# A change to a kernel

A Trainium2 kernel in raw Bass. Each change is traced through the code before it is run; then its result is given, and at the end why.

## The inputs

The reference program's inputs, by name, type and shape:

~~~text
L0_attn_x: float32 [8, 512, 128]
L0_attn_Wg: float32 [128, 128]
L0_attn_bg: float32 [128]
L0_attn_Wi: float32 [128, 128]
L0_attn_bi: float32 [128]
L0_attn_A: float32 [128]
L0_attn_Bp: float32 [128]
L0_attn_Cp: float32 [128]
L0_attn_Dp: float32 [128]
L0_attn_gamma: float32 [128]
L0_attn_beta: float32 [128]
L0_attn_Wfg: float32 [128, 128]
L0_attn_bfg: float32 [128]
L0_attn_Wfu: float32 [128, 128]
L0_attn_bfu: float32 [128]
L0_attn_Wfd: float32 [128, 128]
L0_attn_bfd: float32 [128]
L0_attn_Wo: float32 [128, 128]
L0_attn_bo: float32 [128]
L0_ffn_Wg: float32 [128, 12]
L0_ffn_Wup: float32 [12, 128, 512]
L0_ffn_bup: float32 [12, 512]
L0_ffn_Wdown: float32 [12, 512, 128]
L0_ffn_bdown: float32 [12, 128]
~~~

## The kernel

This version passes the check below. Parts that the changes do not touch are left out, as marked.

~~~python
from contextlib import ExitStack
import concourse.bass as bass
from concourse import mybir
F32 = mybir.dt.float32
BF16 = mybir.dt.bfloat16
U32 = mybir.dt.uint32
I32 = mybir.dt.int32
ALU = mybir.AluOpType
ACT = mybir.ActivationFunctionType
AX = mybir.AxisListType
P = 128
D = 128
HID = 512
C = HID // P
E = 12
EX = E + 1
K = 3
T = 4096
NH = 2
NT = T // P // NH
NQ = NT // 4
NTL = (K * NT * P + E * (P - 1)) // P
NG = (NTL + 3) // 4
CAP = NT * P + P
# ... lines 25 to 31 stand in the diff
RSQRT_SEED = float(0x5F3759DF)
COUNTS = "worked out on the chip from counts of at most a half's tokens"
NPH = 4
TILES = [(n, n % 2, k) for n in range(NPH) for k in range(NTL)]
# ... lines 36 to 78 stand in the diff
        return NG * n + k // 4 + 1
    if k == NTL - 1 and n + 1 < NPH:
        return NG * (n + 1)
    return None
def ring():
    used, last, n = {}, {}, 0
# ... lines 85 to 95 left out
        for step in SLOTS["P"][i]:
# ... lines 97 to 101 left out
class Tick:
    def __init__(self, sem):
        self.sem, self.n = sem, 0
    def on(self, i):
        i.then_inc(self.sem, 1)
        self.n += 1
        return self.n
def macaron_kernel(nc, a, out):
    with ExitStack() as ctx:
        def sb(name, shape, dt=F32):
            return ctx.enter_context(nc.sbuf_tensor(name, shape, dt))
        def sem(name):
            return ctx.enter_context(nc.semaphore(name))
        psum = [ctx.enter_context(nc.psum_tensor(f"ps{i}", [P, 512], F32)) for i in range(8)]
        HB, YB = psum[0:2], psum[2:4]
        xs = [nc.dram_tensor(f"xs{h}", [ROWS, DX[h]], F32, kind="Internal").ap() for h in range(NH)]
        ys = [nc.dram_tensor(f"ys{h}", [NTL * P, D], F32, kind="Internal").ap() for h in range(NH)]
        yk = nc.dram_tensor("yk", [K * NT * P, D], F32, kind="Internal").ap()
        WU = [sb(f"WU{i}", [P, HID]) for i in range(NW)]
        WD = sb("WD", [P, E, HID])
        BU = sb("BU", [P, E * C])
        BD = sb("BD", [P, E * D])
        X = sb("X", [P, NH * NT, D])
        XN = [sb(f"XN{h}", [P, NT, DX[h]]) for h in range(NH)]
# ... lines 126 to 133 left out
        ioei, ioe = sb("ioei", [P, EX], I32), sb("ioe", [P, EX])
        capi, cap = sb("capi", [P, EX], I32), sb("cap", [P, EX])
        ioci, ioc = sb("ioci", [P, NT], I32), sb("ioc", [P, NT])
        iotli, iotl = sb("iotli", [P, NTL], I32), sb("iotl", [P, NTL])
        toki = sb("toki", [P, NT], I32)
        gl = sb("gl", [P, 1])
        one = sb("one", [P, EX])
        pad = sb("pad", [P, DX[1]])
# ... lines 142 to 146 left out
        st6 = [sb(f"st6{c}", [P, 4, 6]) for c in range(NQ)]
        mv = [sb(f"mv{c}", [P, 4, 2]) for c in range(NQ)]
        v1, nr, na, nb = ([sb(f"{n}{c}", [P, 4]) for c in range(NQ)] for n in ("v1", "nr", "na", "nb"))
        IX = [sb(f"IX{c}", [P, 4, 8], U32) for c in range(NQ)]
        WHO = [sb(f"WHO{c}", [P, 4, K]) for c in range(NQ)]
        OH4 = sb("OH4", [P, NQ, K, 4, E], BF16)
        OH = [OH4[:, c] for c in range(NQ)]
        M = [sb(f"M{c}", [P, 4, E], BF16) for c in range(NQ)]
        SLF4, SLD4 = sb("SLF4", [P, NQ, K, 4]), sb("SLD4", [P, NQ, K, 4])
        tk4 = sb("tk4", [P, NQ, K, 4, E])
        SY = [sb(f"SY{h}", [P, NQ, K, 4], U32) for h in range(NH)]
        M01, SL2, tk = sb("M01", [P, 4, E]), sb("SL2", [P, 4, E]), sb("tk", [P, K, 4, E])
        V = [sb(f"V{h}", [P, NT, 8]) for h in range(NH)]
        dV, eV = sb("dV", [P, NT, K]), sb("eV", [P, NT, K])
        sV, rV = sb("sV", [P, NT]), sb("rV", [P, NT])
        WK = [sb(f"WK{h}", [P, NT, K]) for h in range(NH)]
# ... lines 163 to 169 stand in the diff
        eP = [sb(f"eP{n}", [1, E], U32) for n in range(NPH)]
        xl = [sb(f"xl{i}", [P, 4, DX[1]]) for i in range(NXL)]
        xT = [sb(f"xT{i}", [P, 512]) for i in range(2)]
        hT = [sb(f"hT{i}", [P, HID]) for i in range(3)]
        Ys = [sb(f"Ys{i}", [P, 4, D]) for i in range(NYS)]
        eq, dk = sb("eq", [P, 4, 2]), sb("dk", [P, 4])
        row = [sb(f"row{i}", [P, 4], U32) for i in range(NROW)]
        YG = sb("YG", [P, NT, K, D])
        s_x = [sem(f"s_x{i}") for i in range(NH * NQ)]
        s_wg, s_v, s_bur, s_bor, s_b3, s_wdn, s_bd = (sem(n) for n in (
            "s_wg", "s_v", "s_bur", "s_bor", "s_b3", "s_wdn", "s_bd"))
# ... lines 181 to 188 stand in the diff
        s_xl = [sem(f"s_xl{i}") for i in range(NXL)]
# ... lines 190 to 198 stand in the diff
        s_fy = [sem(f"s_fy{q}") for q in range(NQ)]
        xv = a["x"].rearrange("b s d -> (b s) d").rearrange("(t p) d -> p t d", p=P)
        ov = out.rearrange("b s d -> (b s) d").rearrange("(t p) d -> p t d", p=P)
        wup = a["ffn_Wup"].rearrange("e p n -> (e p) n")
# ... lines 203 to 215 left out
        def table(e, t, g, top):
            return nc.values_load_multi_w_load_instructions(
                t[0:1, 4 * g:4 * g + size(g)], engines=(e.engine,), min_val=0, max_val=top,
                skip_runtime_bounds_check_because=COUNTS)[1]
# ... lines 220 to 226 stand in the diff
            e.dma_start(wgate[:], a["ffn_Wg"]).then_inc(s_wg, 16)
            for q in range(1, NQ):
                load_x(q)
            e.dma_start(bur[:], a["ffn_bup"].rearrange("e (c d) -> (e c) d", d=P)).then_inc(s_bur, 16)
# ... lines 231 to 243 left out
            for h in range(NH):
                e.dma_start(xs[h][E * CAP:ROWS, :], pad[:, 0:DX[h]]).then_inc(s_pad[h], 16)
# ... lines 246 to 248 left out
            def load_w(i):
                n, h, k = TILES[i]
                if k % 4 == 0:
                    e.wait_ge(s_tab, n + 1)
                    for j, v in enumerate(table(e, eD[n], k // 4, D * (E - 1))):
                        w_at[j] = v
                if i >= NW:
                    e.wait_ge(s_up, i - NW + 1)
                e.dma_start(WU[i % NW][:], wup[bass.ds(w_at[k % 4], P), :]).then_inc(s_w[i % NW], 16)
            def load_rows(m):
                n, g = m // NG, m % NG
                h = n % 2
                e.wait_ge(s_tab, n + 1)
                at = table(e, eR[n], g, ROWS - P)
                e.wait_ge(s_sc[h], 16 * K * NT * (n // 2 + 1))
                e.wait_ge(s_pad[h], 16 * (1 + E * (n // 2 + 1)))
                if m >= NXL:
                    e.wait_ge(s_xp, m - NXL + 1)
                if m >= 3 * NG + NXL:
# ... lines 268 to 319 stand in the diff
                e.wait_ge(s_cb[q], 3)
                for k in range(K):
                    src = yk.rearrange("(k t p) d -> k p t d", k=K, p=P)[k]
                    e.dma_start(YG[:, 4 * q:4 * q + 4, k, :], src[:, 4 * q:4 * q + 4, :]).then_inc(s_fy[q], 16)
            e.wait_ge(s_fin, 4)
# ... lines 325 to 327 left out
            e.wait_ge(s_fin, 5)
# ... lines 329 to 331 left out
            e.wait_ge(s_fin, 6)
            store(7)
            e.wait_ge(s_out, 16 * NH * NQ)
        @block.gpsimd
        def _(e):
# ... lines 337 to 345 left out
            e.iota(toki[:], [[P, NT]], base=0, channel_multiplier=1).then_inc(s_iota, 1)
# ... lines 347 to 352 left out
            def scatter_x(h, q, p):
                r = 4 * (2 * p + h) + q
                e.wait_ge(s_xn, r + 1)
                e.wait_ge(s_sx, r + 1)
                if p:
                    e.wait_ge(s_xp, NG * (h + 1))
                for j in range(4):
                    for k in range(K):
                        e.indirect_dma_start(
# ... lines 362 to 379 stand in the diff
                e.wait_ge(s_Y, i + 1)
                e.wait_ge(s_row, g + 1)
                e.indirect_dma_start(
                    yk, bass.IndirectOffsetOnAxis(row[g % NROW][:, k % 4:k % 4 + 1], 0),
                    Ys[(3 * NG + g) % NYS][:, k % 4, :], None,
                    bounds_check=K * NT * P - 1, oob_is_err=False).then_inc(s_yk[(3 * NG + g) % NYS], 16)
            for i in range(-1, 3 * NTL):
                for kind, h, q, p in SLOTS["G"][i]:
                    if kind == "K":
# ... lines 389 to 398 stand in the diff
            wd_at = {}
            def bank(step, u=0):
                b, before = USED[step][u]
                if before:
# ... lines 403 to 408 left out
            def side(step):
                kind, h, q, p = step
                r, c = 4 * (2 * p + h) + q + 1, 4 * h + q + 1
                xrq = [XN[h][:, 4 * q + j, 0:D] for j in range(4)]
                if kind == "T":
                    e.wait_ge(s_xn, r)
                    turn4(bank(step), xrq).then_inc(s_tp, 1)
                elif kind == "L":
                    e.wait_ge(s_te, r)
# ... lines 418 to 420 left out
                    i.then_inc(s_lg, 1)
                elif kind == "K":
                    e.wait_ge(s_m, r)
# ... lines 424 to 461 left out
            def turn_x(m):
                n, g = m // NG, m % NG
                ps = bank(("X", m, 0, 0))
                e.wait_ge(s_xl[m % NXL], landed(m))
                for j in range(size(g)):
                    i = e.transpose(ps[:, j * P:(j + 1) * P], xl[m % NXL][:, j, 0:D], ident[:])
                i.then_inc(s_xp, 1)
                e.wait_ge(s_tab, n + 1)
                for j, v in enumerate(table(e, eW[n], g, HID * (E - 1))):
                    wd_at[(m, j)] = v
            def up(i):
                n, h, k = TILES[i]
                m, j = NG * n + k // 4, k % 4
                e.wait_ge(s_w[i % NW], 16 * (i // NW + 1))
                e.wait_ge(s_xh, m + 1)
                if i >= 2:
                    e.wait_ge(s_h, i - 1)
                for c in range(C):
                    x = e.matmul(HB[i % 2][:, c * P:(c + 1) * P], WU[i % NW][:, c * P:(c + 1) * P],
                                 xT[m % 2][:, j * P:(j + 1) * P], start=True, stop=True)
                x.then_inc(s_up, 1)
            def down(i):
                n, h, k = TILES[i]
                r = wd_at.pop((NG * n + k // 4, k % 4))
                e.wait_ge(s_h, i + 1)
                if i >= 2:
                    e.wait_ge(s_Y, i - 1)
                for c in range(C):
                    x = e.matmul(YB[i % 2][:, 0:D], hT[i % 3][:, c * P:(c + 1) * P], WDf[:, bass.ds(r + c * P, P)],
                                 start=(c == 0), stop=(c == C - 1))
                x.then_inc(s_dn, 1)
            e.wait_ge(s_id, 1)
            e.wait_ge(s_bur, 16)
            e.transpose(bank(("B", 0, 0, 0))[:, 0:E * C], bur[:], ident[0:E * C, 0:E * C]).then_inc(s_but, 1)
            e.wait_ge(s_lt, 1)
            e.wait_ge(s_wg, 16)
            for step in SLOTS["P"][-1]:
                side(step)
            turn_x(0)
# ... lines 501 to 516 stand in the diff
                e.matmul(psum[4 + x][:], ident[:], X[:, 4 * g:4 * g + 4, :].rearrange("p t d -> p (t d)"),
                         start=True, stop=False)
                for k in range(K):
# ... lines 520 to 524 left out
        def _(e):
            b_at = {}
            def side(step):
                kind, h, q, p = step
                r, c = 4 * (2 * p + h) + q + 1, 4 * h + q + 1
                xrq = [XN[h][:, 4 * q + j, 0:D] for j in range(4)]
                ps = [psum[b] for b, _ in USED.get(step, [])]
                if kind == "T":
                    e.wait_ge(s_tp, r)
                    e.activation(sT[q][:], ps[0][:], ACT.Copy).then_inc(s_te, 1)
                elif kind == "G":
                    e.wait_ge(s_l1, c)
                    e.wait_ge(s_sc[h], 16 * K * NT)
                    for j in range(4):
# ... lines 539 to 544 stand in the diff
                elif kind in ("A2", "A5"):
                    e.wait_ge(*((s_g2, c) if kind == "A2" else (s_g5, c)))
                    half, whole = (bgh, vec["bg"]) if kind == "A2" else (bfgh, vec["bfg"])
                    e.wait_ge(s_ac, 1)
                    e.activation(tg[q][:], ps[0][:], ACT.Tanh, bias=half[:, 0:1], scale=0.5)
                    e.activation(ag[q][:], ps[0][:], ACT.Identity, bias=whole[:, 0:1]).then_inc(
                        s_a2 if kind == "A2" else s_a5, 1)
                elif kind == "A3":
                    e.wait_ge(s_l3, c)
                    for j in range(4):
                        i = e.activation(xrq[j], ps[0][:, j * P:(j + 1) * P], ACT.Identity, bias=na[q][:, j:j + 1],
                                         scale=nr[q][:, j:j + 1])
                    i.then_inc(s_n3, 1)
# ... lines 558 to 561 left out
                elif kind == "A6":
                    e.wait_ge(s_p6, c)
                    e.activation(sT[q][:], ps[0][:], ACT.Identity, bias=vec["bfd"][:, 0:1], scale=0.5).then_inc(s_e6, 1)
                elif kind == "Z":
                    n = 2 * p + h
                    e.wait_ge(s_dV, n + 1)
                    e.activation(eV[:], dV[:], ACT.Exp).then_inc(s_eV, 1)
                    e.activation(gl[:], gl[:], ACT.Gelu)
            def turn_x(m):
                n, g = m // NG, m % NG
                w = size(g) * P
                e.wait_ge(s_tab, n + 1)
                for j, v in enumerate(table(e, eB[n], g, C * (E - 1))):
                    b_at[(m, j)] = v
                e.wait_ge(s_xp, m + 1)
                if m >= 2:
                    n2, g2 = (m - 2) // NG, (m - 2) % NG
                    e.wait_ge(s_up, NTL * n2 + 4 * g2 + size(g2))
                e.activation(xT[m % 2][:, 0:w], psum[USED[("X", m, 0, 0)][0][0]][:, 0:w], ACT.Copy).then_inc(s_xh, 1)
            def gelu(i):
# ... lines 582 to 586 left out
                for c in range(C):
                    x = e.activation(hT[i % 3][:, c * P:(c + 1) * P], HB[i % 2][:, c * P:(c + 1) * P], ACT.Gelu,
                                     bias=BU[:, bass.ds(b + c, 1)])
                x.then_inc(s_h, 1)
            e.wait_ge(s_but, 1)
            e.activation(BU[:], psum[USED[("B", 0, 0, 0)][0][0]][:, 0:E * C], ACT.Copy).then_inc(s_bu, 1)
            for step in SLOTS["A"][-1]:
                side(step)
            turn_x(0)
# ... lines 596 to 601 stand in the diff
                    side(step)
            for x, q in enumerate((0, 2)):
                e.wait_ge(s_fy[q], 16 * K)
# ... lines 605 to 609 left out
            for x, q in enumerate((0, 2)):
                g = NQ + q
                e.wait_ge(s_fp, x + 1)
                e.activation(X[:, 4 * g:4 * g + 4, :].rearrange("p t d -> p (t d)"), psum[4 + x][:], ACT.Copy
                             ).then_inc(s_fe, 1)
        @block.vector
# ... lines 616 to 625 stand in the diff
                dv.on(i)
                e.wait_ge(s_dv, dv.n)
                dv.on(e.tensor_scalar(v1[q][:], mv[q][:, :, 1], eps, None, ALU.add))
                e.wait_ge(s_dv, dv.n)
                dv.on(e.tensor_scalar(nr[q][:].bitcast(I32), v1[q][:].bitcast(I32), -0.5, RSQRT_SEED, ALU.mult, ALU.add))
                e.wait_ge(s_dv, dv.n)
                dv.on(e.tensor_tensor(na[q][:], v1[q][:], nr[q][:], ALU.mult))
                for n in range(3):
                    e.wait_ge(s_dv, dv.n)
                    dv.on(e.scalar_tensor_tensor(nb[q][:], na[q][:], -0.5, nr[q][:], ALU.mult, ALU.mult))
                    e.wait_ge(s_dv, dv.n)
                    if n < 2:
# ... lines 638 to 659 stand in the diff
                g = 4 * h + q
                xq = [X[:, 4 * g + j, :] for j in range(4)]
                ps = [psum[b] for b, _ in USED.get(step, [])]
                who = XN[1][:, 4 * q:4 * q + 4, D:D + K] if h else WHO[q][:]
                if kind == "N":
                    if p == 0:
# ... lines 666 to 676 stand in the diff
                    e.wait_ge(s_lg, r)
                    if p:
                        e.wait_ge(s_sc[h], 16 * K * NT)
# ... lines 680 to 697 left out
                    e.tensor_tensor(M[q][:], M01[:], OH[q][:, 2, :, :], ALU.add).then_inc(s_m, 1)
                elif kind == "K":
                    ct = ps[0]
                    before = cap[:, 0:E] if q == 0 else RC[h][:, (q - 1) % 2, :]
                    e.wait_ge(s_ct, r)
                    if p:
                        e.wait_ge(s_sc[h], 16 * K * NT)
# ... lines 705 to 709 left out
                    dv.on(e.tensor_tensor(
                        tk[:, :, :, :].rearrange("p k t e -> p k (t e)"),
                        OH[q][:, :, :, :].rearrange("p k t e -> p k (t e)"),
                        SL2[:, :, :].rearrange("p t e -> p (t e)").rearrange("p (o n) -> p o n", o=1).to_broadcast(
                            [P, K, 4 * E]), ALU.mult))
                    e.wait_ge(s_dv, dv.n)
# ... lines 716 to 726 stand in the diff
                    e.wait_ge(s_a2, c)
                    e.scalar_tensor_tensor(ag[q][:], i2[:], vec["bi"][:, 0:1], ag[q][:], ALU.add, ALU.mult).then_inc(s_c1, 1)
                    e.wait_ge(s_c1, c)
                    dv.on(e.scalar_tensor_tensor(tg[q][:], tg[q][:], 1.0, ag[q][:], ALU.add, ALU.mult))
                elif kind == "C2":
                    e.wait_ge(s_dv, dv.n)
                    dv.on(e.tensor_tensor_scan(sT[q][:], vec["A"][:, 0:1].to_broadcast([P, 512]), tg[q][:], 0.0,
                                               ALU.mult, ALU.add))
                    dv.on(e.tensor_scalar(ag[q][:], tg[q][:], cD[:, 0:1], None, ALU.mult))
                    e.wait_ge(s_dv, dv.n)
                    e.scalar_tensor_tensor(sT[q][:], sT[q][:], cB[:, 0:1], ag[q][:], ALU.mult, ALU.add).then_inc(s_c2, 1)
# ... lines 738 to 745 stand in the diff
                    e.wait_ge(s_a5, c)
                    dv.on(e.scalar_tensor_tensor(ag[q][:], i5[:], vec["bfu"][:, 0:1], ag[q][:], ALU.add, ALU.mult))
                    e.wait_ge(s_dv, dv.n)
                    e.scalar_tensor_tensor(tg[q][:], tg[q][:], 1.0, ag[q][:], ALU.add, ALU.mult).then_inc(s_u5, 1)
                elif kind == "A7":
# ... lines 751 to 820 stand in the diff
                if n == 3:
                    e.wait_ge(s_xl[m % NXL], landed(m))
                    dv.on(e.tensor_tensor(
                        eq[:, 0:k, :], xl[m % NXL][:, 0:k, D + 1:D + K],
                        EF[n][:, 4 * g:4 * g + k].rearrange("p (j o) -> p j o", o=1).to_broadcast([P, k, 2]), ALU.is_equal))
                    e.wait_ge(s_dv, dv.n)
                    dv.on(e.scalar_tensor_tensor(dk[:, 0:k], eq[:, 0:k, 1], 2.0, eq[:, 0:k, 0], ALU.mult, ALU.add))
                    e.wait_ge(s_dv, dv.n)
                    if g >= NROW:
                        e.wait_ge(*stored(m - NROW))
                    e.scalar_tensor_tensor(row[g % NROW][:, 0:k], dk[:, 0:k], float(NT * P), xl[m % NXL][:, 0:k, DX[1] - 1],
                                           ALU.mult, ALU.add).then_inc(s_row, 1)
                for j, v in enumerate(table(e, eD[n], g, D * (E - 1))):
                    bd_at[(m, j)] = v
            def bias_down(i):
                n, h, k = TILES[i]
                e.wait_ge(s_dn, i + 1)
                m = NG * n + k // 4
                if k % 4 == 0 and m >= NYS:
                    e.wait_ge(*stored(m - NYS))
                e.tensor_tensor(Ys[m % NYS][:, k % 4, :], YB[i % 2][:, 0:D], BD[:, bass.ds(bd_at.pop((m, k % 4)), D)],
                                ALU.add).then_inc(s_Y, 1)
# ... lines 843 to 847 left out
            e.memset(pad[:, DX[1] - 1:DX[1]], OUTSIDE).then_inc(s_cst, 1)
# ... lines 849 to 855 left out
            for n in range(3):
                e.tensor_copy(bob[n][:], bor[n][:]).then_inc(s_bp, 1)
                e.wait_ge(s_bp, 2 * n + 1)
                if n < 2:
                    e.tensor_tensor(bor[n + 1][:], bor[n][:], bob[n][:], ALU.subtract).then_inc(s_bp, 1)
# ... lines 861 to 866 left out
            e.tensor_scalar(cD[:], vec["Dp"][:], 0.5, None, ALU.mult)
            dv.on(e.tensor_tensor(bc[:], vec["Bp"][:], vec["Cp"][:], ALU.mult))
            e.wait_ge(s_dv, dv.n)
# ... lines 870 to 879 stand in the diff
            for q in (1, 3):
                g = NQ + q
                e.wait_ge(s_fy[q], 16 * K)
                for k in range(K):
                    for j in range(4):
# ... lines 885 to 888 left out
                        if k == K - 1 and j == 3:
                            i.then_inc(s_fin, 1)
# ... lines 891 to 911 left out
~~~

## The check

Each version is built for the chip and then run in the instruction-level simulator with its race detector on. The run must end, and the outputs must be finite and agree with the reference within bounds. A version can fail by a data race, a semaphore race, a deadlock, NaN or inf, wrong values, a read of memory that it has not written, or a refusal by the build. The simulator fills memory that was never written with NaN and refuses most reads of bytes that still belong to an earlier tile.

## Change 1, to the kernel above

~~~diff
--- before.py
+++ after.py
@@ -25,7 +25,7 @@
 ROWS = E * CAP + P
 DX = (D, D + 4)
 OUTSIDE = 1.0e5
-NW = 4
+NW = 6
 NXL = 3
 NYS = 6
 NROW = 7
@@ -36,43 +36,57 @@
 NI = len(TILES)
 def size(g):
     return min(4, NTL - 4 * g)
-FIRST = [("V", "N", 0), ("PA", "T", 0), ("V", "N", 1), ("PV", "L", 0), ("PA", "T", 1), ("PVG", "K", 0), ("V", "N", 2),
-         ("PV", "L", 1), ("PA", "T", 2), ("PVG", "K", 1), ("V", "N", 3), ("PV", "L", 2), ("PA", "T", 3),
+FIRST = [("VA", "N", 0), ("PA", "T", 0), ("VA", "N", 1), ("PV", "L", 0), ("PA", "T", 1), ("PVG", "K", 0), ("VA", "N", 2),
+         ("PV", "L", 1), ("PA", "T", 2), ("PVG", "K", 1), ("VA", "N", 3), ("PV", "L", 2), ("PA", "T", 3),
          ("PVG", "K", 2), ("PV", "L", 3), ("PVG", "K", 3)]
-ROUTE = [("V", "N", 0), ("PA", "T", 1), ("PV", "L", 3), ("PVG", "K", 5)]
-CHAIN = [("G", "Y", 0), ("V", "G0", 0), ("V", "G1", 1), ("V", "G2", 2), ("V", "S1", 3), ("A", "G", 4), ("PA", "A1", 5),
-         ("PA", "A2", 6), ("V", "C1", 7), ("V", "C2", 8), ("P", "A3", 9), ("V", "S3", 9), ("A", "A3", 10),
-         ("PA", "A4", 11), ("PA", "A5", 12), ("V", "U5", 13), ("PA", "A6", 14), ("PV", "A7", 15), ("V", "N", 16),
-         ("PA", "T", 18), ("PV", "L", 19), ("PVG", "K", 21)]
-CHAIN_AT = (9, 16, 23, 30)
-TABLE_AT = (42, 53, 53)
-FINAL_AT = (14, 28, 42)
+ROUTE = [("V", "N", 0), ("V", "N'", 1), ("A", "N", 2), ("PA", "T", 3), ("PV", "L", 4), ("PVG", "K", 6)]
+ROUTE_AT = (2, 9, 16, 23)
+CHAIN = [("V", "G0", -4), ("V", "G1", -3), ("V", "G2", -1), ("V", "G3", 0), ("V", "S1", 1), ("A", "G", 2), ("PA", "A1", 3),
+         ("PA", "A2", 4), ("V", "C1", 5), ("V", "C2", 6), ("P", "A3", 7), ("V", "S3", 7), ("V", "S3'", 8), ("A", "A3", 9),
+         ("PA", "A4", 10), ("PA", "A5", 11), ("V", "U5", 12), ("PA", "A6", 13), ("PV", "A7", 14), ("V", "N", 15),
+         ("V", "N'", 16), ("A", "N", 17), ("PA", "T", 18), ("PV", "L", 19), ("PVG", "K", 20)]
+CHAIN_AT = (14, 20, 26, 32)
+TABLES = [("V", "Z0", 0), ("A", "Z", 1), ("V", "Z1", 1), ("V", "Z2", 2), ("V", "Z3", 3), ("V", "Z4", 4)]
+TABLES_AT = (30, 53, 53)
+FINAL_AT = tuple(10 + (17 * t) // 4 for t in range(NT))
 def schedule():
-    slots = {x: {i: [] for i in range(-1, NI + 3)} for x in "PAVGS"}
+    slots = {x: {i: [] for i in range(-1, NI)} for x in "PAVGS"}
     def put(engines, i, kind, h, q, p):
         for x in engines:
             slots[x][i].append((kind, h, q, p))
+    def tables(i, h, p):
+        for engines, kind, at in TABLES:
+            put(engines, i + at, kind, h, 0, p)
+        for x in range(E // 2):
+            put("S", min(i + 1 + x, NTL * (2 * p + h) - 4), "P", h, x, p)
     for engines, kind, q in FIRST:
         put(engines, -1, kind, 0, q, 0)
-    put("VAS", -1, "Z", 0, 0, 0)
+        if kind == "N":
+            put("V", -1, "N'", 0, q, 0)
+    for engines, kind, _ in TABLES:
+        put(engines, -1, kind, 0, 0, 0)
+    for x in range(E // 2):
+        put("S", -1, "P", 0, x, 0)
     for q in range(NQ):
         for engines, kind, at in ROUTE:
-            put(engines, 4 + 9 * q + at, kind, 1, q, 0)
-    put("VAS", TABLE_AT[0], "Z", 1, 0, 0)
+            put(engines, ROUTE_AT[q] + at, kind, 1, q, 0)
+    tables(TABLES_AT[0], 1, 0)
     for n in (1, 2):
         h = n - 1
         for q in range(NQ):
-            put("G", NTL * n + 4, "Y", h, q, 0)
-            for engines, kind, at in CHAIN[1:]:
+            put("G", NTL * n, "Y", h, q, 0)
+        for q in range(NQ):
+            for engines, kind, at in CHAIN:
                 put(engines, NTL * n + CHAIN_AT[q] + at, kind, h, q, 1)
-        put("VAS", NTL * n + TABLE_AT[n], "Z", h, 0, 1)
-    for q in range(NQ):
-        at = NTL * 3 + FINAL_AT[q] if q < 3 else NI + 2
-        for k in range(K):
-            put("V", at, f"F{k}", 0, q, 1)
+        tables(NTL * n + TABLES_AT[n], h, 1)
+    for t in range(NT):
+        put("V", NTL * 3 + min(FINAL_AT[t], NTL - 1), f"F{t % 4}", 0, t // 4, 1)
     return slots
 SLOTS = schedule()
 RING = {"T": 1, "L": 1, "K": 1, "A1": 1, "A2": 2, "A3": 1, "A4": 1, "A5": 2, "A6": 1, "A7": 1}
+def downs(i):
+    k = TILES[i][2]
+    return [i - 2, i - 1, i] if k == NTL - 1 else [i - 2] if k >= 2 else []
 def next_group(i):
     n, _, k = TILES[i]
     if k % 4 == 0 and k // 4 + 1 < NG:
@@ -163,7 +177,7 @@
         SX = [sb(f"SX{h}", [P, K, NT], U32) for h in range(NH)]
         RC = [sb(f"RC{h}", [P, 2, E]) for h in range(NH)]
         cnt, nte, end, base, dlt = (sb(n, [P, EX]) for n in ("cnt", "nte", "end", "base", "dlt"))
-        gt, ge = sb("gt", [P, E, NT]), sb("ge", [P, NTL, EX])
+        gt, ge, stp = sb("gt", [P, E, NT]), sb("ge", [P, NTL, E]), sb("stp", [P, E])
         ei, RF, RR = sb("ei", [P, NTL]), sb("RF", [1, NTL]), sb("RR", [1, NTL])
         EF = [sb(f"EF{n}", [P, NTL]) for n in range(NPH)]
         eB, eD, eW, eR = ([sb(f"{x}{n}", [1, NTL], U32) for n in range(NPH)] for x in ("eB", "eD", "eW", "eR"))
@@ -181,8 +195,8 @@
         s_dv, s_pool = sem("s_dv"), sem("s_pool")
         s_iota, s_id, s_lt, s_cst, s_bp, s_ac, s_but, s_bu = (sem(n) for n in (
             "s_iota", "s_id", "s_lt", "s_cst", "s_bp", "s_ac", "s_but", "s_bu"))
-        s_xn, s_tp, s_te, s_lg, s_m, s_ct, s_sx, s_tab, s_dV, s_eV, s_sy = (sem(n) for n in (
-            "s_xn", "s_tp", "s_te", "s_lg", "s_m", "s_ct", "s_sx", "s_tab", "s_dV", "s_eV", "s_sy"))
+        s_xn, s_tp, s_te, s_lg, s_m, s_ct, s_sx, s_tab, s_dV, s_eV, s_sy, s_ep = (sem(n) for n in (
+            "s_xn", "s_tp", "s_te", "s_lg", "s_m", "s_ct", "s_sx", "s_tab", "s_dV", "s_eV", "s_sy", "s_ep"))
         s_sc = [sem(f"s_sc{h}") for h in range(NH)]
         s_pad = [sem(f"s_pad{h}") for h in range(NH)]
         s_w = [sem(f"s_w{i}") for i in range(NW)]
@@ -190,9 +204,10 @@
         s_xp, s_xh, s_row, s_up, s_h, s_dn, s_Y = (sem(n) for n in (
             "s_xp", "s_xh", "s_row", "s_up", "s_h", "s_dn", "s_Y"))
         s_ys, s_yk = ([sem(f"{n}{i}") for i in range(NYS)] for n in ("s_ys", "s_yk"))
-        s_yg, s_cb = ([sem(f"{n}{q}") for q in range(NQ)] for n in ("s_yg", "s_cb"))
-        s_l1, s_n1, s_t1, s_e1, s_g2, s_i2, s_a2, s_c1, s_c2, s_t3, s_l3, s_n3 = (sem(n) for n in (
-            "s_l1", "s_n1", "s_t1", "s_e1", "s_g2", "s_i2", "s_a2", "s_c1", "s_c2", "s_t3", "s_l3", "s_n3"))
+        s_yg = [sem(f"s_yg{t}") for t in range(NT)]
+        s_cb = [sem(f"s_cb{q}") for q in range(NQ)]
+        s_l1, s_l2, s_n1, s_t1, s_e1, s_g2, s_i2, s_a2, s_c1, s_c2, s_t3, s_l3, s_n3 = (sem(n) for n in (
+            "s_l1", "s_l2", "s_n1", "s_t1", "s_e1", "s_g2", "s_i2", "s_a2", "s_c1", "s_c2", "s_t3", "s_l3", "s_n3"))
         s_t4, s_e4, s_g5, s_i5, s_a5, s_u5, s_p6, s_e6, s_p7, s_X = (sem(n) for n in (
             "s_t4", "s_e4", "s_g5", "s_i5", "s_a5", "s_u5", "s_p6", "s_e6", "s_p7", "s_X"))
         s_fin, s_out, s_fs, s_fp, s_fe = (sem(n) for n in ("s_fin", "s_out", "s_fs", "s_fp", "s_fe"))
@@ -220,7 +235,7 @@
         block = ctx.enter_context(nc.Block())
         @block.sync
         def _(e):
-            w_at = {}
+            w_at, pad_at = {}, {}
             def load_x(q):
                 e.dma_start(X[:, 4 * q:4 * q + 4, :], xv[:, 4 * q:4 * q + 4, :]).then_inc(s_x[q], 16)
             load_x(0)
@@ -268,52 +283,51 @@
                     e.wait_ge(s_row, g - NXL + 1)
                 for j in range(size(g)):
                     e.dma_start(xl[m % NXL][:, j, 0:DX[h]], xs[h][bass.ds(at[j], P), :]).then_inc(s_xl[m % NXL], 16)
-            def pads(h, p):
+            def pads(h, x, p):
                 n = 2 * p + h
-                e.wait_ge(s_tab, n + 1)
-                _, at = nc.values_load_multi_w_load_instructions(
-                    eP[n][0:1, :], engines=(e.engine,), min_val=0, max_val=E * CAP - P,
-                    skip_runtime_bounds_check_because=COUNTS)
+                if x % 2 == 0:
+                    e.wait_ge(s_ep, n + 1)
+                    _, at = nc.values_load_multi_w_load_instructions(
+                        eP[n][0:1, 2 * x:2 * x + 4], engines=(e.engine,), min_val=0, max_val=E * CAP - P,
+                        skip_runtime_bounds_check_because=COUNTS)
+                    for j in range(4):
+                        pad_at[j] = at[j]
                 if p:
                     e.wait_ge(s_xp, NG * (h + 1))
-                for x in range(E):
-                    e.dma_start(xs[h][bass.ds(at[x], P), :], pad[:, 0:DX[h]]).then_inc(s_pad[h], 16)
+                for j in (0, 1):
+                    e.dma_start(xs[h][bass.ds(pad_at[2 * (x % 2) + j], P), :], pad[:, 0:DX[h]]).then_inc(s_pad[h], 16)
             def store_y(m):
                 n, g = m // NG, m % NG
                 if n == 2 and g == 0:
-                    for q in range(NQ):
-                        e.wait_ge(s_yg[q], 16 * 4 * K)
+                    for t in range(NT):
+                        e.wait_ge(s_yg[t], 16 * K)
                 e.wait_ge(s_Y, NTL * n + 4 * g + size(g))
                 e.dma_start(ys[n % 2].rearrange("(j p) d -> p j d", p=P)[:, 4 * g:4 * g + size(g), :],
                             Ys[m % NYS][:, 0:size(g), :]).then_inc(s_ys[m % NYS], 16)
             def store(g):
                 e.dma_start(ov[:, 4 * g:4 * g + 4, :], X[:, 4 * g:4 * g + 4, :]).then_inc(s_out, 16)
-            pads(0, 0)
-            load_w(0)
-            load_w(1)
+            for step in SLOTS["S"][-1]:
+                pads(*step[1:])
+            for i in range(4):
+                load_w(i)
             load_rows(0)
             load_rows(1)
             for i, (n, h, k) in enumerate(TILES):
-                for kind, sh, q, p in SLOTS["S"][i]:
-                    if kind == "Z":
-                        pads(sh, p)
-                if n == 3 and k in FINAL_AT and k != FINAL_AT[0]:
-                    q = FINAL_AT.index(k)
-                    e.wait_ge(s_fin, q)
-                    store(q - 1)
+                for step in SLOTS["S"][i]:
+                    pads(*step[1:])
+                for q in range(1, NQ):
+                    if n == 3 and k == min(FINAL_AT[4 * q], NTL - 1):
+                        e.wait_ge(s_fin, q)
+                        store(q - 1)
                 m = NG * n + k // 4
                 if k % 4 == 0 and k // 4 + 2 < NG:
                     load_rows(m + 2)
+                if i + 4 < NI:
+                    load_w(i + 4)
+                if n < 3 and k % 4 == 2 and 1 <= k // 4 < NG - 1:
+                    store_y(m - 1)
                 if n + 1 < NPH and k in (NTL - 3, NTL - 2):
                     load_rows(NG * (n + 1) + k - (NTL - 3))
-                if i + 2 < NI:
-                    load_w(i + 2)
-                if 3 <= i < 3 * NTL + 3:
-                    n3, h3, k3 = TILES[i - 3]
-                    if k3 % 4 == 3 or k3 == NTL - 1:
-                        store_y(NG * n3 + k3 // 4)
-            e.wait_ge(s_fin, 3)
-            store(2)
             for m in range(4 * NG - NYS, 4 * NG):
                 e.wait_ge(*stored(m))
             for q in range(NQ):
@@ -362,18 +376,17 @@
                             xs[h], bass.IndirectOffsetOnAxis(SX[h][:, k, 4 * q + j:4 * q + j + 1], 0),
                             XN[h][:, 4 * q + j, :], None, bounds_check=E * CAP - 1, oob_is_err=False
                         ).then_inc(s_sc[h], 16)
-            def gather_y(n, t):
+            def gather_y(n, t, k):
                 h, q = n % 2, t // 4
-                if t == 0:
+                if t == 0 and k == 0:
                     e.wait_ge(s_sy, n + 1)
                     for m in range(NG * (n + 1) - NYS, NG * (n + 1)):
                         e.wait_ge(*stored(m))
-                if n and t % 4 == 0:
+                if n and t % 4 == 0 and k == 0:
                     e.wait_ge(s_cb[q], n)
-                for k in range(K):
-                    e.indirect_dma_start(
-                        YG[:, t, k, :], None, ys[h], bass.IndirectOffsetOnAxis(SY[h][:, q, k, t % 4:t % 4 + 1], 0),
-                        bounds_check=NTL * P - 1, oob_is_err=False).then_inc(s_yg[q], 16)
+                e.indirect_dma_start(
+                    YG[:, t, k, :], None, ys[h], bass.IndirectOffsetOnAxis(SY[h][:, q, k, t % 4:t % 4 + 1], 0),
+                    bounds_check=NTL * P - 1, oob_is_err=False).then_inc(s_yg[t], 16)
             def scatter_y(i):
                 n, h, k = TILES[i]
                 g = k // 4
@@ -389,10 +402,14 @@
                         scatter_x(h, q, p)
                     elif kind == "Y":
                         for t in range(4 * q, 4 * q + 4):
-                            gather_y(h, t)
+                            for k in range(K):
+                                gather_y(h, t, k)
             for x in range(NTL):
-                for t in range((x * 6) // 17, min(NT, (x * 6 + 6) // 17)):
-                    gather_y(2, t)
+                if x < K * NT:
+                    gather_y(2, x // K, x % K)
+                if x >= 3:
+                    scatter_y(3 * NTL + x - 3)
+            for x in range(NTL - 3, NTL):
                 scatter_y(3 * NTL + x)
         @block.tensor
         def _(e):
@@ -501,16 +518,14 @@
             e.wait_ge(s_b3, 48)
             e.wait_ge(s_wdn, 16 * E)
             e.wait_ge(s_v, 16 * (len(vec) + len(wat)))
-            for i in range(NI + 2):
-                if i < NI:
-                    up(i)
-                if i >= 2:
-                    down(i - 2)
-                if i < NI:
-                    if next_group(i) is not None:
-                        turn_x(next_group(i))
-                    for step in SLOTS["P"][i]:
-                        side(step)
+            for i in range(NI):
+                up(i)
+                for x in downs(i):
+                    down(x)
+                if next_group(i) is not None:
+                    turn_x(next_group(i))
+                for step in SLOTS["P"][i]:
+                    side(step)
             for x, q in enumerate((0, 2)):
                 g = NQ + q
                 e.wait_ge(*drained(LAST[x]))
@@ -539,6 +554,14 @@
                         i = e.activation(xrq[j], X[:, 16 * h + 4 * q + j, :], ACT.Identity, bias=na[q][:, j:j + 1],
                                          scale=nr[q][:, j:j + 1])
                     i.then_inc(s_n1, 1)
+                elif kind == "N":
+                    e.wait_ge(s_l2, r)
+                    if p:
+                        e.wait_ge(s_sc[h], 16 * K * NT)
+                    for j in range(4):
+                        i = e.activation(xrq[j], X[:, 16 * h + 4 * q + j, :], ACT.Identity, bias=na[q][:, j:j + 1],
+                                         scale=nr[q][:, j:j + 1])
+                    i.then_inc(s_xn, 1)
                 elif kind == "A1":
                     e.wait_ge(s_t1, c)
                     e.activation(sT[q][:], ps[0][:], ACT.Copy).then_inc(s_e1, 1)
@@ -596,6 +619,12 @@
             e.wait_ge(s_bu, 1)
             for i in range(NI):
                 gelu(i)
+                n, h, k = TILES[i]
+                if k == NTL - 1 and n < 3:
+                    for g in (NG - 2, NG - 1):
+                        e.wait_ge(s_Y, NTL * n + 4 * g + size(g))
+                        e.dma_start(ys[n % 2].rearrange("(j p) d -> p j d", p=P)[:, 4 * g:4 * g + size(g), :],
+                                    Ys[(NG * n + g) % NYS][:, 0:size(g), :]).then_inc(s_ys[(NG * n + g) % NYS], 16)
                 if next_group(i) is not None:
                     turn_x(next_group(i))
                 for step in SLOTS["A"][i]:
@@ -616,10 +645,9 @@
         def _(e):
             dv = Tick(s_dv)
             bd_at = {}
-            def stats(q, src, eps):
-                for j in range(4):
-                    i = e.bn_stats(st6[q][:, j, :], src[j])
-                dv.on(i)
+            def stat(q, j, src):
+                dv.on(e.bn_stats(st6[q][:, j, :], src))
+            def norm(q, eps, s):
                 e.wait_ge(s_dv, dv.n)
                 for j in range(4):
                     i = e.bn_aggr(mv[q][:, j, :], st6[q][:, j, :])
@@ -638,22 +666,19 @@
                         dv.on(e.scalar_tensor_tensor(na[q][:], nb[q][:], 1.5, na[q][:], ALU.add, ALU.mult))
                     dv.on(e.scalar_tensor_tensor(nr[q][:], nb[q][:], 1.5, nr[q][:], ALU.add, ALU.mult))
                 e.wait_ge(s_dv, dv.n)
-            def combine(n, q, k):
-                h = n % 2
-                g = 4 * h + q
-                if k == 0:
-                    e.wait_ge(s_yg[q], 16 * 4 * K * (n + 1))
-                e.wait_ge(s_dv, dv.n)
-                for j in range(4):
-                    i = e.scalar_tensor_tensor(X[:, 4 * g + j, :], YG[:, 4 * q + j, k, :], WK[h][:, 4 * q + j, k:k + 1],
-                                               X[:, 4 * g + j, :], ALU.mult, ALU.add)
-                    if j < 3:
+                e.scalar_tensor_tensor(na[q][:], mv[q][:, :, 0], -1.0, nr[q][:], ALU.mult, ALU.mult).then_inc(s, 1)
+            def combine(n, t):
+                h, q = n % 2, t // 4
+                x = X[:, NT * h + t, :]
+                e.wait_ge(s_yg[t], 16 * K * (n + 1))
+                for k in range(K):
+                    i = e.scalar_tensor_tensor(x, YG[:, t, k, :], WK[h][:, t, k:k + 1], x, ALU.mult, ALU.add)
+                    if k == K - 1 and t % 4 == 3:
+                        i.then_inc(s_cb[q], 1)
+                        e.wait_ge(s_cb[q], n + 1)
+                    else:
                         dv.on(i)
-                i.then_inc(s_cb[q] if k == K - 1 else s_dv, 1)
-                if k == K - 1:
-                    e.wait_ge(s_cb[q], n + 1)
-                else:
-                    dv.n += 1
+                        e.wait_ge(s_dv, dv.n)
             def side(step):
                 kind, h, q, p = step
                 r, c = 4 * (2 * p + h) + q + 1, 4 * h + q + 1
@@ -666,11 +691,10 @@
                         e.wait_ge(s_x[g], 16)
                     else:
                         e.wait_ge(s_X, c)
-                    stats(q, xq, 1e-5)
-                    for j in range(4):
-                        i = e.tensor_scalar(XN[h][:, 4 * q + j, 0:D], xq[j], mv[q][:, j, 0:1], nr[q][:, j:j + 1],
-                                            ALU.subtract, ALU.mult)
-                    i.then_inc(s_xn, 1)
+                    for j in range(4):
+                        stat(q, j, xq[j])
+                elif kind == "N'":
+                    norm(q, 1e-5, s_l2)
                 elif kind == "L":
                     lg = ps[0]
                     v = V[h][:, 4 * q:4 * q + 4, :]
@@ -716,11 +740,12 @@
                     dv.on(e.tensor_reduce(SLF4[:, q], tk[:], AX.X, ALU.add))
                     e.wait_ge(s_dv, dv.n)
                     e.tensor_copy(SX[h][:, :, 4 * q:4 * q + 4], SLF4[:, q]).then_inc(s_sx, 1)
-                elif kind in ("G0", "G1", "G2"):
-                    combine(h, q, int(kind[1]))
+                elif kind in ("G0", "G1", "G2", "G3"):
+                    j = int(kind[1])
+                    combine(h, 4 * q + j)
+                    stat(q, j, xq[j])
                 elif kind == "S1":
-                    stats(q, xq, 1e-5)
-                    e.scalar_tensor_tensor(na[q][:], mv[q][:, :, 0], -1.0, nr[q][:], ALU.mult, ALU.mult).then_inc(s_l1, 1)
+                    norm(q, 1e-5, s_l1)
                 elif kind == "C1":
                     i2 = psum[USED[("A2", h, q, p)][1][0]]
                     e.wait_ge(s_i2, c)
@@ -738,8 +763,10 @@
                 elif kind == "S3":
                     t3 = psum[USED[("A3", h, q, p)][0][0]]
                     e.wait_ge(s_t3, c)
-                    stats(q, [t3[:, j * P:(j + 1) * P] for j in range(4)], 1e-3)
-                    e.scalar_tensor_tensor(na[q][:], mv[q][:, :, 0], -1.0, nr[q][:], ALU.mult, ALU.mult).then_inc(s_l3, 1)
+                    for j in range(4):
+                        stat(q, j, t3[:, j * P:(j + 1) * P])
+                elif kind == "S3'":
+                    norm(q, 1e-3, s_l3)
                 elif kind == "U5":
                     i5 = psum[USED[("A5", h, q, p)][1][0]]
                     e.wait_ge(s_i5, c)
@@ -751,70 +778,71 @@
                     e.wait_ge(s_p7, c)
                     x4 = X[:, 4 * g:4 * g + 4, :]
                     e.tensor_tensor(x4, x4, ps[0][:, :].rearrange("p (t d) -> p t d", d=D), ALU.add).then_inc(s_X, 1)
-                elif kind == "Z":
-                    tail(h, p)
-                elif kind in ("F0", "F1", "F2"):
-                    combine(2, q, int(kind[1]))
-                    if kind == "F2":
+                elif kind in ("F0", "F1", "F2", "F3"):
+                    combine(2, 4 * q + int(kind[1]))
+                    if kind == "F3":
                         e.tensor_copy(gl[:], one[:, 0:1]).then_inc(s_fin, 1)
-            def tail(h, p):
+                else:
+                    tables(kind, h, p)
+            def tables(kind, h, p):
                 n = 2 * p + h
-                last = RC[h][:, (NQ - 1) % 2, :]
                 e.wait_ge(s_dv, dv.n)
-                e.tensor_tensor(dV[:], V[h][:, :, 0:K], V[h][:, :, 0:1].to_broadcast([P, NT, K]), ALU.subtract
-                                ).then_inc(s_dV, 1)
-                dv.on(e.tensor_tensor(cnt[:, 0:E], last, cap[:, 0:E], ALU.subtract))
-                e.wait_ge(s_dv, dv.n)
-                e.tensor_copy(eP[n][:], last[0:1, :])
-                dv.on(e.tensor_tensor(
-                    gt[:], cnt[:, 0:E].rearrange("p (e o) -> p e o", o=1).to_broadcast([P, E, NT]),
-                    ioc[:, :].rearrange("p (o t) -> p o t", o=1).to_broadcast([P, E, NT]), ALU.is_gt))
-                e.wait_ge(s_dv, dv.n)
-                dv.on(e.tensor_reduce(nte[:, 0:E], gt[:], AX.X, ALU.add))
-                e.wait_ge(s_dv, dv.n)
-                dv.on(e.tensor_tensor_scan(end[:], one[:], nte[:], 0.0, ALU.mult, ALU.add))
-                e.wait_ge(s_dv, dv.n)
-                dv.on(e.tensor_tensor(base[:], end[:], nte[:], ALU.subtract))
-                dv.on(e.tensor_tensor(
-                    ge[:, :, 0:E], iotl[:, :].rearrange("p (i o) -> p i o", o=1).to_broadcast([P, NTL, E]),
-                    end[:, 0:E].rearrange("p (o e) -> p o e", o=1).to_broadcast([P, NTL, E]), ALU.is_ge))
-                e.wait_ge(s_dv, dv.n - 1)
-                dv.on(e.scalar_tensor_tensor(dlt[:], base[:], float(P), cap[:], ALU.mult, ALU.subtract))
-                e.wait_ge(s_dv, dv.n)
-                dv.on(e.tensor_reduce(EF[n][:], ge[:, :, 0:E], AX.X, ALU.add))
-                e.wait_ge(s_dv, dv.n)
-                dv.on(e.tensor_scalar(ei[:], EF[n][:], float(E - 1), None, ALU.min))
-                dv.on(e.tensor_tensor(
-                    ge[0:1], EF[n][0:1, :].rearrange("p (i o) -> p i o", o=1).to_broadcast([1, NTL, EX]),
-                    ioe[0:1, :].rearrange("p (o e) -> p o e", o=1).to_broadcast([1, NTL, EX]), ALU.is_equal))
-                e.wait_ge(s_dv, dv.n)
-                dv.on(e.tensor_tensor(
-                    ge[0:1], ge[0:1], dlt[0:1, :].rearrange("p (o e) -> p o e", o=1).to_broadcast([1, NTL, EX]), ALU.mult))
-                e.tensor_scalar(eB[n][:], ei[0:1, :], float(C), None, ALU.mult)
-                e.tensor_scalar(eD[n][:], ei[0:1, :], float(D), None, ALU.mult)
-                e.tensor_scalar(eW[n][:], ei[0:1, :], float(HID), None, ALU.mult)
-                e.wait_ge(s_dv, dv.n)
-                dv.on(e.tensor_reduce(RF[:], ge[0:1], AX.X, ALU.add))
-                e.wait_ge(s_dv, dv.n)
-                dv.on(e.scalar_tensor_tensor(RR[:], iotl[0:1, :], float(P), RF[:], ALU.mult, ALU.subtract))
-                e.wait_ge(s_dv, dv.n)
-                e.tensor_scalar(eR[n][:], RR[:], float(E * CAP), None, ALU.min).then_inc(s_tab, 1)
-                if n < 3:
+                if kind == "Z0":
+                    last = RC[h][:, (NQ - 1) % 2, :]
+                    e.tensor_tensor(dV[:], V[h][:, :, 0:K], V[h][:, :, 0:1].to_broadcast([P, NT, K]), ALU.subtract
+                                    ).then_inc(s_dV, 1)
+                    dv.on(e.tensor_tensor(cnt[:, 0:E], last, cap[:, 0:E], ALU.subtract))
+                    e.wait_ge(s_dv, dv.n)
+                    e.tensor_copy(eP[n][:], last[0:1, :]).then_inc(s_ep, 1)
                     dv.on(e.tensor_tensor(
-                        tk4[:].rearrange("p q k t e -> p (q k t) e"), OH4[:].rearrange("p q k t e -> p (q k t) e"),
-                        dlt[:, 0:E].rearrange("p (o e) -> p o e", o=1).to_broadcast([P, NQ * K * 4, E]), ALU.mult))
-                    e.wait_ge(s_dv, dv.n)
-                    dv.on(e.tensor_reduce(SLD4[:], tk4[:], AX.X, ALU.add))
-                    e.wait_ge(s_dv, dv.n)
-                    e.tensor_tensor(SY[h][:], SLF4[:], SLD4[:], ALU.add).then_inc(s_sy, 1)
-                e.wait_ge(s_eV, n + 1)
-                dv.on(e.tensor_reduce(sV[:], eV[:], AX.X, ALU.add))
-                e.wait_ge(s_dv, dv.n)
-                dv.on(e.reciprocal(rV[:], sV[:]))
-                e.wait_ge(s_dv, dv.n)
-                dv.on(e.scalar_tensor_tensor(
-                    WK[h][:], eV[:], 0.5, rV[:, :].rearrange("p (t o) -> p t o", o=1).to_broadcast([P, NT, K]),
-                    ALU.mult, ALU.mult))
+                        gt[:], cnt[:, 0:E].rearrange("p (e o) -> p e o", o=1).to_broadcast([P, E, NT]),
+                        ioc[:, :].rearrange("p (o t) -> p o t", o=1).to_broadcast([P, E, NT]), ALU.is_gt))
+                    e.wait_ge(s_dv, dv.n)
+                    dv.on(e.tensor_reduce(nte[:, 0:E], gt[:], AX.X, ALU.add))
+                    e.wait_ge(s_dv, dv.n)
+                    dv.on(e.tensor_tensor_scan(end[:], one[:], nte[:], 0.0, ALU.mult, ALU.add))
+                    e.wait_ge(s_dv, dv.n)
+                    dv.on(e.tensor_tensor(base[:], end[:], nte[:], ALU.subtract))
+                    e.wait_ge(s_dv, dv.n)
+                    dv.on(e.scalar_tensor_tensor(dlt[:], base[:], float(P), cap[:], ALU.mult, ALU.subtract))
+                    e.wait_ge(s_dv, dv.n)
+                    dv.on(e.tensor_tensor(stp[:], dlt[:, 1:EX], dlt[:, 0:E], ALU.subtract))
+                elif kind == "Z1":
+                    dv.on(e.tensor_tensor(
+                        ge[:], iotl[:, :].rearrange("p (i o) -> p i o", o=1).to_broadcast([P, NTL, E]),
+                        end[:, 0:E].rearrange("p (o e) -> p o e", o=1).to_broadcast([P, NTL, E]), ALU.is_ge))
+                    e.wait_ge(s_dv, dv.n)
+                    dv.on(e.tensor_reduce(EF[n][:], ge[:], AX.X, ALU.add))
+                elif kind == "Z2":
+                    dv.on(e.tensor_tensor(
+                        ge[0:1], ge[0:1], stp[0:1, :].rearrange("p (o e) -> p o e", o=1).to_broadcast([1, NTL, E]), ALU.mult))
+                    dv.on(e.tensor_scalar(ei[:], EF[n][:], float(E - 1), None, ALU.min))
+                    e.wait_ge(s_dv, dv.n - 1)
+                    dv.on(e.tensor_reduce(RF[:], ge[0:1], AX.X, ALU.add))
+                elif kind == "Z3":
+                    dv.on(e.scalar_tensor_tensor(RR[:], iotl[0:1, :], float(P), RF[:], ALU.mult, ALU.subtract))
+                    e.tensor_scalar(eB[n][:], ei[0:1, :], float(C), None, ALU.mult)
+                    e.tensor_scalar(eD[n][:], ei[0:1, :], float(D), None, ALU.mult)
+                    e.tensor_scalar(eW[n][:], ei[0:1, :], float(HID), None, ALU.mult)
+                    e.wait_ge(s_dv, dv.n)
+                    e.tensor_scalar(eR[n][:], RR[:], float(E * CAP), None, ALU.min).then_inc(s_tab, 1)
+                elif kind == "Z4":
+                    if n < 3:
+                        dv.on(e.tensor_tensor(
+                            tk4[:].rearrange("p q k t e -> p (q k t) e"), OH4[:].rearrange("p q k t e -> p (q k t) e"),
+                            dlt[:, 0:E].rearrange("p (o e) -> p o e", o=1).to_broadcast([P, NQ * K * 4, E]), ALU.mult))
+                        e.wait_ge(s_dv, dv.n)
+                        dv.on(e.tensor_reduce(SLD4[:], tk4[:], AX.X, ALU.add))
+                        e.wait_ge(s_dv, dv.n)
+                        e.tensor_tensor(SY[h][:], SLF4[:], SLD4[:], ALU.add).then_inc(s_sy, 1)
+                    e.wait_ge(s_eV, n + 1)
+                    dv.on(e.tensor_reduce(sV[:], eV[:], AX.X, ALU.add))
+                    e.wait_ge(s_dv, dv.n)
+                    dv.on(e.reciprocal(rV[:], sV[:]))
+                    e.wait_ge(s_dv, dv.n)
+                    dv.on(e.scalar_tensor_tensor(
+                        WK[h][:], eV[:], 0.5, rV[:, :].rearrange("p (t o) -> p t o", o=1).to_broadcast([P, NT, K]),
+                        ALU.mult, ALU.mult))
             def turn_x(m):
                 n, g = m // NG, m % NG
                 k = size(g)
@@ -870,10 +898,10 @@
             e.tensor_scalar(cB[:], bc[:], 0.5, None, ALU.mult).then_inc(s_ac, 1)
             e.wait_ge(s_bd, 16)
             turn_x(0)
-            for i in range(NI + 3):
-                if 2 <= i < NI + 2:
-                    bias_down(i - 2)
-                if i < NI and next_group(i) is not None:
+            for i in range(NI):
+                for x in downs(i):
+                    bias_down(x)
+                if next_group(i) is not None:
                     turn_x(next_group(i))
                 for step in SLOTS["V"][i]:
                     side(step)
~~~

### Trace

1. Hunks in order.
- `NW` 4→6: two more `WU` buffers and two more `s_w`.
- Schedule tables: `N` split into V `N`, V `N'`, ACT `N`; `G0..G3`; `S3'`; `Z0..Z4`; new `P` steps; slots end at NI-1; `downs(i)` added.
- `ge` shrinks to E columns; `stp` [P,E] is new.
- Semaphores: `s_ep`, `s_l2`, and `s_yg` per t (16).
- SP: `pads` in six pieces, `load_w` four ahead, `store_y` moved, `store` moved.
- Pool: `gather_y` per k, phase-3 interleave.
- PE, V: `downs` loops. ACT: `N` normalise, plus `ys` stores at phase ends.
- V: `stat`/`norm`, `combine(n,t)`, `tables`, F0..F3.

2. Constants. NT=16, NQ=4, NTL=(6144+1524)//128=59, NG=15, size(14)=3, NI=236. Slot keys run -1..235. The last chain step is 118+32+20=170. The last Z4 is 118+53+4=175. `min(FINAL_AT[t], 58)` caps t=12..15 at slot 235. P steps cap at NTL*(2p+h)-4 = 55, 114, 173. No key is out of range among the printed puts. The loops inside `ring()` are left out.

3. Space and semaphores. `WU` grows 4096 bytes per partition. The large printed buffers (WD 24576, YG 24576, X 16384, XN 16640, WU 12288, Ys 12288 and others) leave tens of KiB below about 208 KiB. The printed semaphores number about 120, below the 256 on the core, of which some are reserved.

4. Does `load_w` reuse a buffer early? Load i waits `s_up >= i-5`, so up(i-6), the previous user of WU[i%6], has finished. PE waits `16*(i//6+1)`; no two loads in flight share a slot's semaphore. At SP tile i the load is i+4 and needs up(i-2), which is behind PE. No cycle.

5. Does SP block at a phase end? Load of the next phase's tile 0 comes at k=55 and waits `s_tab`, which Z3 raises in V slot 56. V slot 56 needs down(54), issued after up(56). Weight 56 was issued at k=52, and group 14's rows at k=48. So V reaches Z3 while SP waits. Pads at k=54 and 55 need Z0 of slot 53; `load_rows` at k=56 and 57 follow the pads that raise `s_pad`. Closed.

6. Pad pieces: x=0,2,4 read eP columns 0:4, 4:8, 8:12; odd x uses values 2 and 3. All twelve experts are covered. `s_ep` is attached to the eP copy itself. For p=1, `s_xp >= NG*(h+1)` precedes the overwrite.

7. `downs`: k=0,1 give none, k=2 gives tile 0, k=57 gives 55, k=58 gives 56, 57, 58. Each tile appears once. At k=58, down(58) needs gelu(58), and gelu(58) needs only up(58) and older downs; down(58) also needs bias_down(56), which V does first in its own list. V and PE pop their tables before `turn_x` of the next phase. YB alternation is held by `s_Y >= i-1`. The lines inside `gelu` that guard `hT` are left out; three buffers still suffice, since down(i-3) is issued before up(i) needs gelu.

8. Are all Ys groups stored? SP at k=6,10,...,54 stores g=0..12; ACT at k=58 stores 13 and 14. g=12 waits tiles 48..51, and bias_down(51) is in V slot 53, so SP at k=54 moves. ACT waits `s_Y` for tile 58 after gelu(58); PE and V need nothing later from ACT for it. Z4 in V slot 57 needs ACT's Z of slot 54, already past. Both queues increment `s_ys[m%6]`, but Ys[m%6] is rewritten only after `stored(m-NYS)`, so the counts stay ordered.

9. Could ACT's phase-2 write of ys[0] race with phase-0 gathers, with no `s_yg` wait on ACT? Its `s_Y` value comes from V after V's combine waited `s_yg[t] >= 48` for every t. That order closes it.

10. Gathers: each t gets 3 DMAs, 48 per phase. V waits 48*(n+1). The next phase's gather for q waits `s_cb[q] >= n`, signalled after t=4q+3's last product; earlier t's are waited through `s_dv`. SP's `s_yg[t] >= 48` cannot be met by mixed phases. First trip at slot 59 waits `stored(9..14)`, supplied by SP and ACT in phase 0.

11. Phase 3: gather x covers (x//3, x%3) up to x=47; scatters cover 0..55, then 56..58. Gather for t=15 needs scatters through tile 43 only, while its F step is at slot 58. V's first bias of group 14 waits the store of group 8, reached by Pool at x=38. SP's stores at k=27, 44, 58 wait F3 of slots 22, 39, 56. No ring of waits.

12. The normalise on ACT: V's `norm` ends with `na = -mean*nr` and increments `s_l2`; ACT waits `s_l2 >= r`, r running 1..16 in V's order, and writes nr*x+na, which equals the old form. May V overwrite `na[q]`, `nr[q]` while ACT reads? The next norm of q follows V's L(q), which waits `s_lg`, behind PE's T on `s_xn`, behind ACT's writes. For S1→G→S3' the link is `s_t3`; for S3'→A3→N' it is `s_p7`. X rewritten by F or G is ordered the same way. XN reuse has the `s_sc` wait.

13. `stat` in G steps: `combine` waits its own result by `s_dv` or `s_cb` before bn_stats reads. The Trainium skill says the drain does not make a same-engine read-after-write safe; these waits supply it. `combine` has no opening `s_dv` wait for WK: the Z4 product for n=0 sits in slot -1 and many full `s_dv` waits follow before slot 69; likewise for n=1 and n=2. Closed.

14. The new RF: sum of ge[e]*stp[e] telescopes to dlt[EF]-dlt[0]. dlt[0] = base[0]*P - cap[0]; base[0]=end[0]-nte[0]=0. cap's fill is left out, but eP (first free row) is `last`=cap+count with lower bound 0 and cnt=last-cap, so expert 0 starts at row 0. For unused tiles EF=12 selects dlt[12], and the `min` caps at E*CAP. Values stay below 2^24. Each Z piece opens on `s_dv`, covering ge, ei, RF, dlt and stp; `stp` is written in Z0 before Z2 reads it. OH4 and SLF4 are not rewritten between Z0 and Z4, as the next L lies several slots later.

15. Auxiliary PSUM banks: taking a rotation of four, A3 of q=2 (slot 7, k=33) is followed by K and A7 at slot 8 and A1 of the next q at slot 9, so the row turn at k=36 waits on ACT's A3 in slot 9. ACT lists that A3 before its own part of the row turn at k=36, and A3 needs S3' of V slot 8. No cycle. A2's second bank is read by C1 in slot 5 and reused at slot 6 at the earliest; A5's by U5 in slot 12, reused at 13 at the earliest. `drained` lines are left out and are keyed on steps that did not change. S3's PSUM reads and ACT's A3 of that bank are separated by `s_l3`.

16. Weighing: no printed fault survives. The riskiest new access is ACT's store of groups 13 and 14 into ys beside SP's stores and Pool's gathers; `e.wait_ge(s_Y, NTL * n + 4 * g + size(g))` with V's earlier `s_yg` waits closes it. The remaining doubt lies in the omitted ring and semaphore lines. The forecast is a pass.

Verdict before the run: it passes the check (chance of passing: 80 in 100).

### Result

The version passed the check. It also gave the right result on a Trainium2 chip.

## Why change 1 passed

A near version deadlocked:

~~~text
DeadlockException: Deadlock detected!
simulate(): machine quiescent with 13 timeline(s) still parked — deadlock:
  Core 0: SP waits for an instruction of its own.
  Core 0: SP is stuck at I-2392 (EventSemaphore, just before kernel.py:285): s_pad0 (Sem139) is 304 and must be >= 400. SP I-2418 (DMACopy, kernel.py:298) would add 16, but comes 10 instructions after this wait, on the same engine; 5 more instructions would add to it.
  Core 0: DVE is stuck at I-25948 (EventSemaphore, just before kernel.py:869): s_dn (Sem155) is 118 and must be >= 119. PE I-11060 (Matmult, kernel.py:507) would add 1, but comes 34 instructions after I-10982, where PE is stuck; 117 more instructions would add to it.
[cut]
~~~

From that version to this one:

~~~diff
--- before.py
+++ after.py
@@ -59,5 +59,5 @@
             put(engines, i + at, kind, h, 0, p)
         for x in range(E // 2):
-            put("S", i + 1 + x if i + x + 1 < NTL * (2 * p + h) else NTL * (2 * p + h) - 1, "P", h, x, p)
+            put("S", min(i + 1 + x, NTL * (2 * p + h) - 4), "P", h, x, p)
     for engines, kind, q in FIRST:
         put(engines, -1, kind, 0, q, 0)
@@ -317,5 +317,5 @@
                     pads(*step[1:])
                 for q in range(1, NQ):
-                    if n == 3 and k == FINAL_AT[4 * q]:
+                    if n == 3 and k == min(FINAL_AT[4 * q], NTL - 1):
                         e.wait_ge(s_fin, q)
                         store(q - 1)
~~~

The place that could break most easily is the row load at a phase change. At `k in (NTL - 3, NTL - 2)`, SP runs `load_rows` for the next phase, which waits `e.wait_ge(s_pad[h], 16 * (1 + E * (n // 2 + 1)))`. The `pads` pieces that raise `s_pad` are now spread over slots of the same SP queue.

For h=0, p=1 the tables start at slot 112, so pieces would fall in slots 113 to 118. The line `put("S", min(i + 1 + x, NTL * (2 * p + h) - 4), "P", h, x, p)` caps them at 114 (k=55), one tile before the wait in tile 115.

The near version capped at 117. Pieces 0, 1 and 2 ran in slots 113 to 115, giving 16*(1+12+6) = 304. The wait needs 16*25 = 400, and the six missing DMAs stood behind it, in slots 116 and 117. The message agrees: "SP waits for an instruction of its own", with I-2418 and 5 more. DVE's `s_dn` wait is likely downstream, since PE lacks the rows.

The earlier passing kernel issued all twelve pads at one "Z" slot, 112.

The second differing line matters too: `FINAL_AT[12]` is 61, so without `min` the test for `store(2)` never fires and `s_out` could not reach 128 (not run to that point). The rule, that an in-order queue cannot pass a wait fed by its own later instruction, comes from code and message.

The trace in hindsight. The forecast was right. Step 5 decided it: "`load_rows` at k=56 and 57 follow the pads that raise `s_pad`". Step 2 had the caps 55, 114 and 173, and step 11 the last store at k=58. Both places where the near version differs were therefore covered, though step 16 named ACT's `ys` store as the riskiest access.



Step 15 assumed "a rotation of four" for the auxiliary banks, step 14 inferred cap's fill, and step 7's `hT` guard and step 3's totals also rested on left-out lines. The pass settles those doubts for this version in the simulator; the separate chip run gave the right result.

To carry over. When one batch of DMAs is split over later slots of an in-order queue, find the wait on that same queue that needs the whole count, and check that the last piece's slot, after any cap, comes before it in every phase.
